# A four-layer graph neural network with attention over 2048 nodes

A Trainium2 kernel in raw Bass, and a series of changes to it. Each change is traced through the code, then its result is given.

The kernel runs a stack of graph layers on a 2048 by 256 feature array `x` and a dense adjacency, in 16 row blocks of 128 partitions. In the first phase 32 half row blocks of the adjacency pass through six `slots`; ScalarE writes the fp16 high part into `nat`, VectorE writes the low part, and the tensor engine sums degrees. The same loop interleaves layer-0 work: `h0_relu` makes `hrelu`, `h0_transposes` turns it in PSUM, `h0_high` and `h0_low` split it into `h0_t`, and `h0_products` multiplies by the split weight. Later phases reuse the bytes of one arena and the eight PSUM banks. Each engine has its own instruction stream, and counting semaphores such as `nat_lo_done`, `h0_t_ps` and `h0_lo_done` order the engines against each other.

## The inputs

The reference program's inputs, by name, type and shape:

~~~text
x: float32 [2048, 256]
adj: float32 [2048, 2048]
L0_gnn_weight: float32 [256, 256]
L0_gnn_bias: float32 [256]
L2_gnn_W: float32 [256, 1024]
L2_gnn_a: float32 [4, 512, 1]
L3_gnn_weight: float32 [256, 256]
~~~

## The kernel

This version passes the check below. Parts that the changes do not touch are left out, as marked.

~~~python
from contextlib import ExitStack
import concourse.bass as bass
from concourse import mybir
F32 = mybir.dt.float32
F16 = mybir.dt.float16
ALU = mybir.AluOpType
ACT = mybir.ActivationFunctionType
AX_X = mybir.AxisListType.X
RMAX = bass.bass_isa.ReduceOp.max
P = 128
KB = 1024
ADJ_SCALE = 256.0
H_SCALE = 16.0
W_SCALE = 16.0
P_SCALE = 4096.0
LN_EPS = 1e-5
NORM_EPS = 1e-12
SLOPE = 0.01
def gnn_stack(nc, x_d, adj_d, w0_d, b0_d, w2_d, a2_d, w3_d, out_d):
    N, D = x_d.shape
    NB = N // P
    DC = D // P
    HEADS = a2_d.shape[0]
    HD = HEADS * D
    DE = D + 1
    DS = D + 2
    QB = 4
    NQ = NB // QB
    HALF = N // 2
    HBK = NB // 2
    TG = 4
    SLOTS = 6
    HALVES = 2 * NB
    XP = NB // 4
# ... lines 35 to 37 left out
    at_dram = nc.dram_tensor("adj_t_parts", (NB, P, 2 * N), F16, kind="Internal").ap()
    e_dram = nc.dram_tensor("exp_adj_t", (NB, NB, P, P), F32, kind="Internal").ap()
    u_dram = nc.dram_tensor("u_rows", (NB, HEADS, P), F32, kind="Internal").ap()
    with ExitStack() as ctx:
        def sb(name, shape, dt):
            return ctx.enter_context(nc.sbuf_tensor(name, shape, dt))
        def sem(name):
            return ctx.enter_context(nc.semaphore(name))
        x = sb("x", [P, NB, D], F32)
        ident = sb("ident", [P, P], F32)
        ident16 = sb("ident16", [P, P], F16)
        ones16 = sb("ones16", [P, P], F16)
        row_pair = sb("row_pair", [P, 2, D], F32)
        bias = row_pair[:, 0, :]
# ... lines 52 to 76 left out
        ARENA = 184 * KB + 512
        arena = sb("arena", [P, ARENA // 4], F32)
        def view(off, shape, dt):
            size = 4 if dt == F32 else 2
            n = 1
            for s in shape:
                n *= s
            words = (n * size + 3) // 4
            v = arena[:, off // 4:off // 4 + words]
            if dt == F16:
                v = v.bitcast(F16)
            if len(shape) == 1:
                return v
            names = " ".join("abcd"[:len(shape)])
            return v.rearrange(f"p ({names}) -> p {names}", **{"abcd"[k]: s for k, s in enumerate(shape)})
        nat = view(0, [NB, 2, NB, P], F16)
        G0 = 128 * KB
        g_hi = view(G0, [NB, D], F16)
        g_lo = view(G0 + 8 * KB, [NB, D], F16)
        w0_f = view(G0, [DC, D], F32)
        w0_hi = view(G0 + 2 * KB, [DC, D], F16)
        w0_lo = view(G0 + 3 * KB, [DC, D], F16)
        w3_f = view(G0 + 4 * KB, [DC, D], F32)
        w3_s = view(G0 + 6 * KB, [DC, D], F16)
        hrelu = view(G0 + 8 * KB, [2, D], F32)
        h0_t = view(G0 + 10 * KB, [2, 2 * DC, P], F16)
        H1 = 144 * KB
        hw = view(H1, [NB, D], F32)
        h1_hi = view(H1, [NB, DS], F16)
        h1_lo = view(H1 + NB * DS * 2, [NB, D], F16)
        STG = 162 * KB
        stage = view(STG, [4, HALF], F32)
        slots = [view(STG + 4 * KB * k, [HALF], F32) for k in range(5)] + [view(G0 + 12 * KB, [HALF], F32)]
        LN = 178 * KB
        ln_relu = view(LN, [2, D], F32)
        nat_max = view(LN + 2 * KB, [N], F16)
        HT = HEADS * NB * DS * 2
        H2T = 2 * HT + 48 * KB
        at = view(0, [2, 2, NB, P], F16)
        mask = view(16 * KB, [2, NB, P], F16)
        e_out = view(24 * KB, [2, NB, P], F32)
        w2_f = view(56 * KB, [DC, HD], F32)
        a_bc = view(64 * KB, [HEADS * 2 * D], F32)
        wa_junk = view(LN + 2 * KB, [D], F32)
        h2_hi = view(74 * KB, [2, D], F16)
        h2_lo = view(75 * KB, [2, D], F16)
        h2_t = view(H2T, [2 * DC, N], F16)
        w2_hi = view(H2T + 16 * KB, [DC, HD], F16)
        w2_lo = view(H2T + 20 * KB, [DC, HD], F16)
        ht_hi = view(0, [HEADS, NB, DS], F16)
        ht_lo = view(HT, [HEADS, NB, DS], F16)
        PR = 2 * HT
        prob = view(PR, [4, QB * P], F32)
        p_hi = view(PR + 8 * KB, [4, QB * P], F16)
        p_lo = view(PR + 12 * KB, [4, QB * P], F16)
        U = PR + 16 * KB
        u_bc = view(U, [HEADS, N], F32)
        RING3 = U + 32 * KB
        at3 = view(RING3, [4, 2, NB, P], F16)
        ba_loop = view(RING3 + 24 * KB, [QB, D], F16)
        bat_loop = view(RING3 + 26 * KB, [2, 2 * DC, P], F16)
        ba_tail = view(RING3 + 40 * KB, [QB, D], F16)
        bat_tail = view(RING3 + 42 * KB, [2, 2 * DC, P], F16)
        head_out = view(RING3 + 28 * KB, [QB, D], F32)
        xw = view(RING3 + 32 * KB, [NB, D], F16)
        up_t = view(RING3 + 32 * KB, [P], F32)
        e_in = view(RING3 + 40 * KB, [NB, QB * P], F32)
        EARLY = 4
        DINV_PIECES = ((0, 1), (1, 4), (4, 9), (9, NB))
        def row_slot(t):
            return 2 + (4 * t) // 3
        ps = ctx.enter_context(nc.psum_tensor("ps", [P, 8, 512], F32))
        def ps16(bank):
            return ps[:, bank, :].bitcast(F16)
        x_in = [sem(f"x_in{p}") for p in range(4)]
        w0_in = sem("w0_in")
        w3_in = sem("w3_in")
        w2_in = sem("w2_in")
        consts = sem("consts")
        ident_zero = sem("ident_zero")
        slot_in = [sem(f"slot_in{k}") for k in range(SLOTS)]
        half_in = [sem(f"half_in{k}") for k in range(4)]
        nat_hi_done = sem("nat_hi_done")
        nat_lo_done = sem("nat_lo_done")
        deg_done = sem("deg_done")
        max_made = sem("max_made")
        ht_ones = sem("ht_ones")
        sum4 = sem("sum4")
        dv = sem("dv")
        stats_done = sem("stats_done")
        rstd_done = sem("rstd_done")
        w3_signed = sem("w3_signed")
        w3_t_ps = sem("w3_t_ps")
# ... lines 170 to 172 left out
        relu0 = sem("relu0")
        h0_hi_done = sem("h0_hi_done")
        h0_lo_done = sem("h0_lo_done")
        h0_t_ps = sem("h0_t_ps")
        hw_ps = sem("hw_ps")
        hw_done = sem("hw_done")
        shift_done = sem("shift_done")
# ... lines 180 to 253 left out
        def _(sp):
            def load_half(n):
                sp.dma_start(slots[n % SLOTS], adj_rows[n // 2][:, (n % 2) * HALF:(n % 2 + 1) * HALF]
                             ).then_inc(slot_in[n % SLOTS], 16)
            def load_x(p):
                sp.dma_start(x[:, XP * p:XP * p + XP, :], x_rows[:, XP * p:XP * p + XP, :]).then_inc(x_in[p], 16)
# ... lines 260 to 270 left out
            def load_pass2(i, b, first):
                for s in range(2):
                    k = 2 * b + s
                    if first:
                        sp.wait_ge(nat_lo_done, HALVES)
                    else:
                        sp.wait_ge(t_ps, 2 * (4 * (i - 1) + k) + 2)
                    sp.dma_start(stage[:, k, :], adj_rows[2 * i + b][:, s * HALF:(s + 1) * HALF]
                                 ).then_inc(half_in[k], 16)
            def store_block(i, b):
                sp.wait_ge(at_lo_done, 4 * (2 * i + b) + 4)
                sp.dma_start(at_dram[2 * i + b], at[:, b, :, :, :].rearrange("p h j n -> p (h j n)")
                             ).then_inc(at_sent[b], 16)
                sp.wait_ge(e_done, 4 * (2 * i + b) + 4)
                sp.dma_start(e_dram[2 * i + b].rearrange("j p n -> p j n"), e_out[:, b, :, :]
                             ).then_inc(e_sent[b], 16)
# ... lines 287 to 306 left out
            def load_e(q, first):
                for g in range(NB // TG):
                    if not first:
                        sp.wait_ge(p_done, (q - 1) * HEADS * NB + (HEADS - 1) * NB + TG * (g + 1))
                    for j in range(TG):
                        sp.dma_start(e_in[:, TG * g + j, :].rearrange("p (r n) -> p r n", r=QB),
                                     e_q[q, g, j]).then_inc(e_loaded[g], 16)
# ... lines 314 to 327 left out
            def store_out(i, k):
                sp.wait_ge(o_done, 4 * i + k + 1)
                sp.dma_start(out_rows[4 * i + k], x[:, 4 * i + k, :]).then_inc(out_sent, 16)
# ... lines 331 to 340 left out
        def _(pool):
            nc.gpsimd.memset(ident[:, :], 0.0).then_inc(ident_zero, 1)
            nc.gpsimd.memset(ones16[:, :], 1.0).then_inc(consts, 1)
            nc.gpsimd.memset(neg_half[:, :], -0.5).then_inc(consts, 1)
            pool.wait_ge(ident_zero, 1)
# ... lines 346 to 377 left out
            for group in range(NQ * HEADS - 1):
                q = group // HEADS
                pool.wait_ge(head_scaled, (group + 1) * QB)
                nc.gpsimd.dma_start(x[:, QB * q:QB * (q + 1), :], head_out[:, :, :], accum_op=ALU.add
                                    ).then_inc(head_added, 16)
        @block.tensor
        def _(pe):
            mm = nc.tensor.matmul
            pe.wait_ge(consts, 4)
            def turn_w3():
                pe.wait_ge(w3_signed, 1)
                for c in range(DC):
                    for oc in range(DC):
                        ins = nc.tensor.transpose(ps16(5)[:, (c * DC + oc) * P:(c * DC + oc + 1) * P],
                                                  w3_s[:, oc, c * P:(c + 1) * P], ident16[:, :])
                ins.then_inc(w3_t_ps, 1)
            def degrees(n):
                j, s = n // 2, n % 2
                pe.wait_ge(nat_lo_done, n + 1)
                for a in range(s * HBK, (s + 1) * HBK):
                    for part in range(2):
                        ins = mm(ps[:, 4, a:a + 1], nat[:, a, part, j, :], ones16[:, 0:1], start=False,
                                 stop=(j == NB - 1 and part == 1), skip_group_check=True)
                return ins
            def h0_transposes(t):
                b = t % 2
                pe.wait_ge(relu0, t + 1)
                if t >= 2:
                    pe.wait_ge(h0_lo_done, t - 1)
                for c in range(DC):
                    ins = nc.tensor.transpose(ps[:, b, c * P:(c + 1) * P], hrelu[:, b, c * P:(c + 1) * P],
                                              ident[:, :])
                ins.then_inc(h0_t_ps, 1)
            def h0_products(t):
                b = t % 2
                pe.wait_ge(h0_lo_done, t + 1)
                if t == 0:
                    pe.wait_ge(w0_lo_done, 1)
                if t >= 2:
                    pe.wait_ge(hw_done, t - 1)
                n = 0
                for ha, wb in ((0, w0_hi), (0, w0_lo), (1, w0_hi)):
                    for c in range(DC):
                        ins = mm(ps[:, 2 + b, 0:D], h0_t[:, b, ha * DC + c, :], wb[:, c, :],
                                 start=(n == 0), stop=(n == 5))
                        n += 1
                ins.then_inc(hw_ps, 1)
            mm(ps[:, 4, 0:NB], ones16[:, :], zero16[:, :], start=True, stop=False, skip_group_check=True)
            def unread(count):
                for k in range(count):
                    mm(ps[:, 6, :], ones16[:, :], nat[:, 0, 0, 0:4, :], start=True, stop=True)
            for n in range(HALVES):
                for t in range(NB):
                    if row_slot(t) + 3 == n:
                        h0_products(t)
                    if row_slot(t) == n:
                        h0_transposes(t)
                ins = degrees(n)
                if n == SLOTS + 12:
                    turn_w3()
                if HALVES - 5 <= n < HALVES - 1:
                    unread(3)
            ins.then_inc(deg_done, 1)
            unread(6)
            def layer0(i, first, only=(0, 1)):
                for b in only:
                    ib = 2 * i + b
                    if not first:
                        pe.wait_ge(y_taken, 2 * i + b - 1)
                    for j in range(NB):
                        mm(ps[:, 2 + b, 0:D], nat[:, ib, 0, j, :], g_hi[:, j, :], start=(j == 0), stop=False)
                        mm(ps[:, 2 + b, 0:D], nat[:, ib, 0, j, :], g_lo[:, j, :], start=False, stop=False)
                        ins = mm(ps[:, 2 + b, 0:D], nat[:, ib, 1, j, :], g_hi[:, j, :], start=False,
                                 stop=(j == NB - 1))
                    ins.then_inc(y_ps, 1)
            for j in range(NB):
                pe.wait_ge(g_lo_done, j + 1)
                s, e = (j == 0), (j == NB - 1)
                for b in range(2):
                    mm(ps[:, 2 + b, 0:D], nat[:, b, 0, j, :], g_hi[:, j, :], start=s, stop=False)
                    mm(ps[:, 2 + b, 0:D], nat[:, b, 0, j, :], g_lo[:, j, :], start=False, stop=False)
                    ins = mm(ps[:, 2 + b, 0:D], nat[:, b, 1, j, :], g_hi[:, j, :], start=False, stop=e)
                    if e:
                        ins.then_inc(y_ps, 1)
            with nc.tensor.Fori(1, NB // 2 - 1) as i:
                layer0(i, False)
            def transpose_group(i, b, g, first):
# ... lines 465 to 471 left out
                for a in range(TG):
                    jb = TG * g + a
                    ins = nc.tensor.transpose(ps[:, 4 + g % 2, a * P:(a + 1) * P],
                                              stage[:, 2 * b + g // 2, (jb % HBK) * P:(jb % HBK + 1) * P],
                                              ident[:, :])
                ins.then_inc(t_ps, 1)
            def products1(i, b, g, first):
# ... lines 479 to 482 left out
                for a in range(TG):
# ... lines 484 to 490 left out
                    s, e = (j == 0), (j == NB - 1)
                    mm(ps[:, 2 * b, 0:DE], at[:, b, 0, j, :], h1_hi[:, j, 0:DE], start=s, stop=False)
                    mm(ps[:, 2 * b, 0:D], at[:, b, 0, j, :], h1_lo[:, j, :], start=False, stop=False)
                    mm(ps[:, 2 * b, 0:DE], at[:, b, 1, j, :], h1_hi[:, j, 0:DE], start=False, stop=e)
                    mm(ps[:, 2 * b + 1, 0:D], mask[:, b, j, :], h1_lo[:, j, :], start=s, stop=False,
                       skip_group_check=True)
                    ins = mm(ps[:, 2 * b + 1, 0:DE], mask[:, b, j, :], h1_hi[:, j, 0:DE], start=False, stop=e,
                             skip_group_check=True)
                return ins
            def h2_transposes(t, b):
                pe.wait_ge(h2_hi_done, t + 1)
                pe.wait_ge(h2_lo_done, t + 1)
                for part, src in enumerate((h2_hi, h2_lo)):
                    for c in range(DC):
                        ins = nc.tensor.transpose(ps16(6)[:, (part * DC + c) * P:(part * DC + c + 1) * P],
                                                  src[:, b, c * P:(c + 1) * P], ident16[:, :])
                ins.then_inc(h2_t_ps, 1)
            def scores(t):
                pe.wait_ge(h2_t_done, t + 1)
                n = 0
                for ha, wb in ((0, wa_hi), (0, wa_lo), (1, wa_hi)):
                    for c in range(DC):
                        ins = mm(ps[:, 7, bass.ds(t * (2 * HEADS), 2 * HEADS)],
                                 h2_t[:, ha * DC + c, bass.ds(t * P, P)], wb[:, c, :], start=(n == 0),
                                 stop=(n == 5), skip_group_check=True)
                        n += 1
                ins.then_inc(sd_ps, 1)
# ... lines 518 to 598 left out
            def binary_turn(q, pair, bank, ba):
                pe.wait_ge(ba_done, QB * q + 2 * pair + 2)
                for k in range(2 * DC):
                    ins = nc.tensor.transpose(ps16(bank)[:, k * P:(k + 1) * P],
                                              ba[:, 2 * pair + k // DC, (k % DC) * P:(k % DC + 1) * P],
                                              ident16[:, :])
                ins.then_inc(ba_t_ps, 1)
            def binary_product(q, pair, bank, bat):
                pe.wait_ge(ba_t_done, 2 * q + pair + 1)
                for k in range(2 * DC):
                    ins = mm(ps[:, bank, (k // DC) * D:(k // DC + 1) * D], bat[:, pair, k, :],
                             bw_t[:, k % DC, :], start=(k % DC == 0), stop=(k % DC == DC - 1))
                ins.then_inc(xw_ps, 1)
            def quarter(q, first):
                for head in range(HEADS):
                    head_products(q, head, first)
            for q in range(NQ):
                quarter(q, q == 0)
            def layer3_products(k, blocks):
                for j in blocks:
                    mm(ps[:, k, 0:D], at3[:, k, 0, j, :], xw[:, j, :], start=(j == 0), stop=False)
                    ins = mm(ps[:, k, 0:D], at3[:, k, 1, j, :], xw[:, j, :], start=False, stop=(j == NB - 1))
                return ins
            pe.wait_ge(xw_done, 2 * (NQ - 1))
# ... lines 623 to 632 left out
            for k in range(4):
                layer3_products(k, range(NB - QB, NB)).then_inc(o_ps, 1)
            with nc.tensor.Fori(1, NB // 4) as i:
                for k in range(4):
                    pe.wait_ge(at3_in[k], 16 * (i + 1))
                    pe.wait_ge(o_done, 4 * (i - 1) + k + 1)
                    layer3_products(k, range(NB)).then_inc(o_ps, 1)
        @block.scalar
        def _(act):
            copy = ACT.Copy
            def adj_high(n):
                j, s = n // 2, n % 2
                act.wait_ge(slot_in[n % SLOTS], 16 * (n // SLOTS + 1))
                nc.scalar.activation(nat[:, s * HBK:(s + 1) * HBK, 0, j, :],
                                     slots[n % SLOTS].rearrange("p (a n) -> p a n", a=HBK), copy,
                                     scale=ADJ_SCALE).then_inc(nat_hi_done, 1)
            def h0_relu(t):
                if t % XP == 0:
                    act.wait_ge(shift_done, t // XP + 1)
                    act.wait_ge(rstd_done, t // XP + 1)
                if t >= 2:
                    act.wait_ge(h0_t_ps, t - 1)
                nc.scalar.activation(hrelu[:, t % 2, :], x[:, t, :], ACT.Relu, bias=neg_shift[:, t:t + 1],
                                     scale=rstd[:, t:t + 1]).then_inc(relu0, 1)
            def h0_high(t):
                act.wait_ge(h0_t_ps, t + 1)
                if t >= 2:
                    act.wait_ge(hw_ps, t - 1)
                nc.scalar.activation(h0_t[:, t % 2, 0:DC, :].rearrange("p a n -> p (a n)"),
                                     ps[:, t % 2, 0:D], copy).then_inc(h0_hi_done, 1)
            def hw_copy(t):
                act.wait_ge(hw_ps, t + 1)
                nc.scalar.activation(hw[:, t, :], ps[:, 2 + t % 2, 0:D], copy,
                                     scale=1.0 / (H_SCALE * W_SCALE)).then_inc(hw_done, 1)
            for n in range(HALVES):
                adj_high(n)
                if n == 2:
                    act.wait_ge(w0_in, 16)
                    nc.scalar.activation(w0_hi, w0_f, copy, scale=W_SCALE).then_inc(w0_hi_done, 1)
                for t in range(NB):
                    if row_slot(t) + 5 == n:
                        hw_copy(t)
                    if row_slot(t) + 1 == n:
                        h0_high(t)
                    if row_slot(t) - 1 == n:
                        h0_relu(t)
                if n == SLOTS + 14:
                    act.wait_ge(w3_t_ps, 1)
                    nc.scalar.activation(bw_t[:, :, :].rearrange("p c d -> p (c d)"), ps16(5)[:, 0:DC * D], copy
                                         ).then_inc(w3_t_done, 1)
            act.wait_ge(hw_done, NB)
            act.wait_ge(hw_ps, NB)
            for t in range(NB):
                for piece, (lo, hi) in enumerate(DINV_PIECES):
                    if t == lo:
                        act.wait_ge(dinv_done, piece + 1)
                nc.scalar.activation(g_hi[:, t, :], hw[:, t, :], copy,
                                     scale=dinv_in[:, t:t + 1]).then_inc(g_hi_done, 1)
            def h1_high(i, b):
                act.wait_ge(relu1, 2 * i + b + 1)
                act.wait_ge(rs1, 2 * i + b + 1)
                nc.scalar.activation(h1_hi[:, 2 * i + b, 0:D], ln_relu[:, b, :], copy,
                                     scale=rstd[:, bass.ds(2 * i + b, 1)]).then_inc(h1_hi_done, 1)
            with nc.scalar.Fori(0, NB // 2 - 1) as i:
                for b in range(2):
                    h1_high(i, b)
            def adj_t_group(i, b, g, first):
                n = 4 * (2 * i + b) + g
                act.wait_ge(t_ps, n + 1)
                if g == 0 and not first:
                    act.wait_ge(l1_ps, 2 * i + b - 1)
                    act.wait_ge(at_sent[b], 16 * i)
                    act.wait_ge(e_sent[b], 16 * i)
                nc.scalar.activation(at[:, b, 0, TG * g:TG * g + TG, :].rearrange("p j n -> p (j n)"),
                                     ps[:, 4 + g % 2, :], copy, scale=ADJ_SCALE).then_inc(at_hi_done, 1)
                nc.scalar.activation(e_out[:, b, TG * g:TG * g + TG, :].rearrange("p j n -> p (j n)"),
                                     ps[:, 4 + g % 2, :], ACT.Exp, bias=amax[:, 2:3]).then_inc(e_done, 1)
            def h2_high(t, b):
                act.wait_ge(relu2, t + 1)
                act.wait_ge(rs2, t + 1)
                nc.scalar.activation(h2_hi[:, b, :], ln_relu[:, b, :], copy,
                                     scale=row_n[:, b, 7:8]).then_inc(h2_hi_done, 1)
            def h2_turned(t):
                act.wait_ge(h2_t_ps, t + 1)
                nc.scalar.activation(h2_t[:, :, bass.ds(t * P, P)],
                                     ps16(6)[:, 0:2 * DC * P].rearrange("p (a n) -> p a n", a=2 * DC), copy
                                     ).then_inc(h2_t_done, 1)
            act.wait_ge(amax_neg, 1)
            act.wait_ge(y_ps, NB - 3)
            for b in range(2):
                for g in (2 * b, 2 * b + 1):
                    adj_t_group(0, 0, g, True)
                h1_high(NB // 2 - 1, b)
            for g in range(NB // TG):
                adj_t_group(0, 1, g, True)
            act.wait_ge(w2_in, 32)
            act.wait_ge(y_ps, NB)
            nc.scalar.activation(w2_hi, w2_f, copy, scale=W_SCALE).then_inc(w2_hi_done, 1)
            def layer1(i):
                for b in range(2):
                    for g in range(NB // TG):
                        adj_t_group(i, b, g, False)
                        if g == 2:
                            h2_high(2 * i + b - 2, b)
                    h2_turned(2 * i + b - 2)
# ... lines 738 to 752 left out
            def ht_high(i):
                for b in range(2):
                    t = 2 * i + b
                    for h in range(HEADS):
                        act.wait_ge(ht_ps, 2 * t + h // 2 + 1)
                        nc.scalar.activation(ht_hi[:, h, t, 0:D],
                                             ps[:, 2 * b + h // 2, (h % 2) * D:(h % 2 + 1) * D], copy,
                                             scale=vp_j[:, t, h:h + 1]).then_inc(ht_hi_done, 1)
# ... lines 761 to 765 left out
            act.wait_ge(ut_ps, 1)
            nc.scalar.activation(up_t[0:HEADS * NB, :], ps[0:HEADS * NB, 4, 0:P], copy).then_inc(ut_done, 1)
            with nc.scalar.Fori(1, NB // 2 - 2) as i:
                ht_high(i)
            for pair in range(2):
                for j in (2 * pair, 2 * pair + 1):
                    act.wait_ge(p_done, j + 1)
                    nc.scalar.activation(p_hi[:, j, :], prob[:, j, :], copy).then_inc(p_hi_done, 1)
                ht_high(NB // 2 - 2 + pair)
            def scale_head(group, b, r):
                if r == 0:
                    act.wait_ge(inv_done, group + 1)
                    if group > 0:
                        act.wait_ge(head_added, 16 * group)
                nc.scalar.activation(head_out[:, r, :], ps[:, 4 * b + r, 0:D], copy,
                                     scale=inv_l[:, b, r:r + 1]).then_inc(head_scaled, 1)
            def hold(r, k):
                nc.scalar.activation(held_act[:, 2 * r + k:2 * r + k + 1], neg_half[:, 0:1], copy)
# ... lines 784 to 802 left out
            def binary_turned(q, pair, bat, bank=0):
                act.wait_ge(ba_t_ps, 2 * q + pair + 1)
                nc.scalar.activation(bat[:, pair, :, :].rearrange("p k n -> p (k n)"),
                                     ps16(bank + pair)[:, 0:2 * DC * P], copy).then_inc(ba_t_done, 1)
            def binary_out(q, pair, bank=2):
                act.wait_ge(xw_ps, 2 * q + pair + 1)
                nc.scalar.activation(xw[:, QB * q + 2 * pair:QB * q + 2 * pair + 2, :].rearrange("p t d -> p (t d)"),
                                     ps[:, bank + pair, :], copy, scale=1.0 / ADJ_SCALE).then_inc(xw_done, 1)
            def head_high(q, hp, b, first, norms=False, turns=False):
                head = 2 * hp + b
                group = q * HEADS + head
                for j in range(EARLY if first else 0, NB):
                    step = group * NB + j
                    act.wait_ge(p_done, step + 1)
                    if not (first and j < 4):
                        act.wait_ge(p_used, step - 3)
                    nc.scalar.activation(p_hi[:, j % 4, :], prob[:, j % 4, :], copy).then_inc(p_hi_done, 1)
                    if not first and 4 <= j < 4 + QB:
                        scale_head(group - 1, 1 - b, j - 4)
# ... lines 822 to 845 left out
        def _(dve):
            v = nc.vector
            made = [0]
            def hold(k):
                v.memset(held[:, k:k + 1], 0.0)
            def link(ins):
                made[0] += 1
                ins.then_inc(dv, 1)
                dve.wait_ge(dv, made[0])
            def sign_w3():
                dve.wait_ge(w3_in, 32)
                link(v.tensor_scalar(w3_s, w3_f, 0.0, None, ALU.is_lt))
                v.scalar_tensor_tensor(w3_s, w3_f, 0.0, w3_s, ALU.is_gt, ALU.subtract).then_inc(w3_signed, 1)
            def x_stats(p):
                dve.wait_ge(x_in[p], 16)
                for t in range(XP * p, XP * p + XP):
                    ins = v.bn_stats(stats[:, t, :], x[:, t, :])
                link(ins)
                for t in range(XP * p, XP * p + XP):
                    ins = v.bn_aggr(mean_var[:, t, :], stats[:, t, :])
                link(ins)
                v.tensor_scalar(var_eps[:, XP * p:XP * p + XP], mean_var[:, XP * p:XP * p + XP, 1], LN_EPS,
                                H_SCALE ** -2, ALU.add, ALU.mult).then_inc(stats_done, 1)
            def x_shift(p):
                dve.wait_ge(rstd_done, p + 1)
                v.scalar_tensor_tensor(neg_shift[:, XP * p:XP * p + XP], mean_var[:, XP * p:XP * p + XP, 0], -1.0,
                                       rstd[:, XP * p:XP * p + XP], ALU.mult, ALU.mult).then_inc(shift_done, 1)
            def adj_low(n):
                j, s = n // 2, n % 2
                dve.wait_ge(nat_hi_done, n + 1)
                v.scalar_tensor_tensor(nat[:, s * HBK:(s + 1) * HBK, 1, j, :],
                                       slots[n % SLOTS].rearrange("p (a n) -> p a n", a=HBK), ADJ_SCALE,
                                       nat[:, s * HBK:(s + 1) * HBK, 0, j, :], ALU.mult, ALU.subtract
                                       ).then_inc(nat_lo_done, 1)
            def h0_low(t):
                dve.wait_ge(h0_hi_done, t + 1)
                v.tensor_tensor(h0_t[:, t % 2, DC:2 * DC, :].rearrange("p a n -> p (a n)"), ps[:, t % 2, 0:D],
                                h0_t[:, t % 2, 0:DC, :].rearrange("p a n -> p (a n)"), ALU.subtract
                                ).then_inc(h0_lo_done, 1)
            for p in range(4):
                x_stats(p)
            for n in range(HALVES):
                adj_low(n)
                if n in (0, 1):
                    x_shift(2 * n)
                    x_shift(2 * n + 1)
                if n == 4:
                    dve.wait_ge(w0_hi_done, 1)
                    v.scalar_tensor_tensor(w0_lo, w0_f, W_SCALE, w0_hi, ALU.mult, ALU.subtract
                                           ).then_inc(w0_lo_done, 1)
                if n == SLOTS + 11:
                    sign_w3()
                for t in range(NB):
                    if row_slot(t) + 2 == n:
                        h0_low(t)
            dve.wait_ge(deg_done, 1)
            v.tensor_scalar(deg[:, :], ps[:, 4, 0:NB], 2.0 ** -16, None, ALU.mult).then_inc(deg_copied, 1)
            dve.wait_ge(hw_done, NB)
            for t in range(NB):
                dve.wait_ge(g_hi_done, t + 1)
                v.scalar_tensor_tensor(g_lo[:, t, :], hw[:, t, :], dinv_in[:, t:t + 1], g_hi[:, t, :],
                                       ALU.mult, ALU.subtract).then_inc(g_lo_done, 1)
            dve.wait_ge(dinv_done, len(DINV_PIECES))
            v.tensor_scalar(dinv_out[:, :], dinv_in[:, :], 2.0 ** -16, None, ALU.mult).then_inc(dinv_scaled, 1)
# ... lines 910 to 914 left out
            def h1_low(t, b):
                dve.wait_ge(h1_hi_done, t + 1)
                v.scalar_tensor_tensor(h1_lo[:, t, :], ln_relu[:, b, :], rstd[:, bass.ds(t, 1)],
                                       h1_hi[:, t, 0:D], ALU.mult, ALU.subtract).then_inc(h1_lo_done, 1)
            def layer0(t, b, maxima, first=False):
                if maxima:
                    for m in range(2):
                        dve.wait_ge(max_made, 2 * t + m + 1)
                        v.tensor_tensor(nat_max, nat_max,
                                        nat[:, 2 * t + m, 0, :, :].rearrange("p a n -> p (a n)"), ALU.max
                                        ).then_inc(max_made, 1)
                v.tensor_tensor(x[:, t, :], x[:, t, :], bias, ALU.add).then_inc(dl, 1)
                dve.wait_ge(dl, CHAIN0 * t + 1)
                dve.wait_ge(y_ps, t + 1)
                v.scalar_tensor_tensor(x[:, t, :], ps[:, 2 + b, 0:D], dinv_out[:, bass.ds(t, 1)], x[:, t, :],
                                       ALU.mult, ALU.add).then_inc(y_taken, 1)
                if not first:
                    h1_low(t - 1, 1 - b)
                dve.wait_ge(y_taken, t + 1)
                hold(0 + 2 * (b % 2))
                v.bn_stats(stats[:, b, :], x[:, t, :]).then_inc(dl, 1)
                dve.wait_ge(dl, CHAIN0 * t + 2)
                hold(1 + 2 * (b % 2))
                v.bn_aggr(mean_var[:, b, :], stats[:, b, :]).then_inc(dl, 1)
                dve.wait_ge(dl, CHAIN0 * t + 3)
                v.tensor_scalar(var_eps[:, bass.ds(t, 1)], mean_var[:, b, 1:2], LN_EPS, H_SCALE ** -2,
                                ALU.add, ALU.mult).then_inc(ve1, 1)
                v.tensor_scalar(ln_relu[:, b, :], x[:, t, :], mean_var[:, b, 0:1], 0.0, ALU.subtract,
                                ALU.max).then_inc(relu1, 1)
            def w2_a(c, heads):
                for h in heads:
                    for side in range(2):
                        k = side * HEADS + h
                        link(v.tensor_tensor_reduce(wa_junk, w2_f[:, c, h * D:(h + 1) * D],
                                                    a_bc[:, (2 * h + side) * D:(2 * h + side + 1) * D],
                                                    W_SCALE, 0.0, ALU.mult, ALU.add, wa[:, c, k:k + 1]))
            layer0(0, 0, True, True)
            layer0(1, 1, True)
            with nc.vector.Fori(1, NB // 4) as i:
# ... lines 954 to 964 left out
            link(v.tensor_copy(wa_hi[:, :, :], wa[:, :, :]))
            v.tensor_tensor(wa_lo[:, :, :], wa[:, :, :], wa_hi[:, :, :], ALU.subtract).then_inc(wa_done, 1)
            dve.wait_ge(amax_all, 1)
            v.tensor_scalar(amax[:, 2:3], amax[:, 1:2], -1.0 / ADJ_SCALE, None, ALU.mult).then_inc(amax_neg, 1)
            def adj_t_group(i, b, g):
                n = 4 * (2 * i + b) + g
                dve.wait_ge(e_done, n + 1)
                v.scalar_tensor_tensor(at[:, b, 1, TG * g:TG * g + TG, :].rearrange("p j n -> p (j n)"),
                                       ps[:, 4 + g % 2, :], ADJ_SCALE,
                                       at[:, b, 0, TG * g:TG * g + TG, :].rearrange("p j n -> p (j n)"),
                                       ALU.mult, ALU.subtract).then_inc(at_lo_done, 1)
                v.tensor_scalar(mask[:, b, TG * g:TG * g + TG, :].rearrange("p j n -> p (j n)"),
                                ps[:, 4 + g % 2, :], 0.0, None, ALU.is_gt).then_inc(mask_done, 1)
# ... lines 978 to 983 left out
            def after(t, k, ins):
                ins.then_inc(dm, 1)
                dve.wait_ge(dm, CHAIN1 * t + k)
            def row_counts(t, b):
                rn = row_n[:, b, :]
                dve.wait_ge(l1_ps, t + 1)
                v.tensor_scalar(rn[:, 0:1], ps[:, 2 * b + 1, D:DE], NORM_EPS ** 2, None, ALU.max
                                ).then_inc(n_done, 1)
                v.tensor_scalar(rn[:, 2:3], ps[:, 2 * b, D:DE], 1.0 / ADJ_SCALE, None, ALU.mult).then_inc(dm, 1)
# ... lines 993 to 1006 left out
            def row_norm(t, b):
                rn = row_n[:, b, :]
                dve.wait_ge(l1_taken, t + 1)
                hold(0 + 2 * (b % 2))
                after(t, 7, v.bn_stats(stats[:, b, :], x[:, t, :]))
                hold(1 + 2 * (b % 2))
                after(t, 8, v.bn_aggr(mean_var[:, b, :], stats[:, b, :]))
                v.tensor_scalar(rn[:, 6:7], mean_var[:, b, 1:2], LN_EPS, H_SCALE ** -2, ALU.add, ALU.mult
                                ).then_inc(ve2, 1)
                v.tensor_scalar(ln_relu[:, b, :], x[:, t, :], mean_var[:, b, 0:1], 0.0, ALU.subtract, ALU.max
                                ).then_inc(relu2, 1)
            def h2_low(t, b):
                dve.wait_ge(h2_hi_done, t + 1)
                v.scalar_tensor_tensor(h2_lo[:, b, :], ln_relu[:, b, :], row_n[:, b, 7:8], h2_hi[:, b, :],
                                       ALU.mult, ALU.subtract).then_inc(h2_lo_done, 1)
            def layer1(i, b, low):
                steps = (row_counts, row_sums, row_norm, h2_low)
                for g in range(NB // TG):
                    if low and g < 1:
                        row_counts(2 * i + b - 2, b)
                    adj_t_group(i, b, g)
                    if low and g < 3:
                        steps[g + 1](2 * i + b - 2, b)
            layer1(0, 1, False)
            dve.wait_ge(w2_hi_done, 1)
            v.scalar_tensor_tensor(w2_lo, w2_f, W_SCALE, w2_hi, ALU.mult, ALU.subtract).then_inc(w2_lo_done, 1)
            with nc.vector.Fori(1, NB // 2) as i:
                for b in range(2):
# ... lines 1035 to 1046 left out
            dmax_bc = dmax[:, 1:2, :].broadcast_to([P, NB, HEADS])
            v.tensor_tensor(w_j[:, :, :], sd[:, :, HEADS:2 * HEADS], dmax_bc, ALU.subtract).then_inc(d_shift, 1)
            link(v.tensor_tensor(up_i[:, :, :], sd[:, :, 0:HEADS], dmax_bc, ALU.add))
            v.tensor_scalar(up_i[:, :, :], up_i[:, :, :], 0.0, None, ALU.max).then_inc(up_arg, 1)
# ... lines 1051 to 1058 left out
            v.scalar_tensor_tensor(ht_lo[:, :, :, D], vp_cols, H_SCALE * W_SCALE, ht_hi[:, :, :, D],
                                   ALU.mult, ALU.subtract).then_inc(ht_ones, 1)
            def numerators(q, h, j, step):
                if h == 0 and j % TG == 0:
                    dve.wait_ge(e_loaded[j // TG], 16 * TG * (q + 1))
                v.scalar_tensor_tensor(prob[:, j % 4, :], u_bc[:, h, q * (QB * P):(q + 1) * (QB * P)],
                                       w_j[:, j, h:h + 1], e_in[:, j, :], ALU.max, ALU.mult).then_inc(p_done, 1)
            def low_part(j, step):
                dve.wait_ge(p_hi_done, step + 1)
                v.tensor_tensor(p_lo[:, j % 4, :], prob[:, j % 4, :], p_hi[:, j % 4, :], ALU.subtract
                                ).then_inc(p_lo_done, 1)
            def ht_low(i):
                for b in range(2):
                    for h in range(HEADS):
                        n = HEADS * (2 * i + b) + h
                        if h % 2 == 0:
                            dve.wait_ge(ht_hi_done, n + 2)
                        v.scalar_tensor_tensor(ht_lo[:, h, 2 * i + b, 0:D],
                                               ps[:, 2 * b + h // 2, (h % 2) * D:(h % 2 + 1) * D],
                                               vp_j[:, 2 * i + b, h:h + 1], ht_hi[:, h, 2 * i + b, 0:D],
                                               ALU.mult, ALU.subtract).then_inc(ht_lo_done, 1)
            with nc.vector.Fori(0, NB // 2 - 2) as i:
                ht_low(i)
# ... lines 1082 to 1088 left out
            def head_inverse(group, b):
                dve.wait_ge(p_used, (group + 1) * NB)
                v.tensor_scalar(inv_l[:, b, :], ps[:, 4 * b:4 * b + QB, D], float(HEADS), None, ALU.mult
                                ).then_inc(sum4, 1)
                dve.wait_ge(sum4, group + 1)
                v.reciprocal(inv_l[:, b, :], inv_l[:, b, :]).then_inc(inv_done, 1)
# ... lines 1095 to 1122 left out
_INS = ["x", "adj", "L0_gnn_weight", "L0_gnn_bias", "L2_gnn_W", "L2_gnn_a", "L3_gnn_weight"]
_OUT = ((2048, 256), "float32")
def kernel(**inputs):
# ... lines 1126 to 1131 left out
    for name in _INS:
        a = _np.ascontiguousarray(inputs[name])
        arrays[f"in_{name}_dram"] = a
        args.append(nc.dram_tensor(f"in_{name}_dram", a.shape, _mybir.dt.from_np(a.dtype),
                                   kind="ExternalInput").ap())
    args.append(nc.dram_tensor("out_dram", _OUT[0], _mybir.dt.from_np(_np.dtype(_OUT[1])),
# ... lines 1138 to 1142 left out
~~~

## The check

Each version is built for the chip and then run in the instruction-level simulator with its race detector on. The run must end, and the outputs must be finite and agree with the reference within bounds. A version can fail by a data race (a PSUM bank conflict among them), a semaphore race, a deadlock, NaN or inf, wrong values, a read of memory that it has not written, or a refusal by the build. The simulator fills memory that was never written with NaN and refuses most reads of bytes that still belong to an earlier tile.

## Change 1, to the kernel above

~~~diff
--- before.py
+++ after.py
@@ -425,7 +425,7 @@
             mm(ps[:, 4, 0:NB], ones16[:, :], zero16[:, :], start=True, stop=False, skip_group_check=True)
             def unread(count):
                 for k in range(count):
-                    mm(ps[:, 6, :], ones16[:, :], nat[:, 0, 0, 0:4, :], start=True, stop=True)
+                    mm(ps[:, 7, :], ones16[:, :], nat[:, 0, 0, 0:4, :], start=True, stop=True)
             for n in range(HALVES):
                 for t in range(NB):
                     if row_slot(t) + 3 == n:
~~~

The matmuls of `unread`, whose results nothing uses, now write PSUM bank 7 instead of bank 6, with the same operands. Two things are to be checked: whether bank 7 of `ps` holds no value still needed at any call of `unread`, and whether every later group in bank 7, such as that of `scores`, starts correctly over what `unread` leaves there.

With `HALVES` = 32, `unread(3)` runs at halves 27 to 30 and `unread(6)` after the loop. Up to there the other tensor instructions write banks 0 and 1 in `h0_transposes`, 2 and 3 in `h0_products`, 4 in `degrees` and 5 in `turn_w3`. `h0_high`, `h0_low`, `hw_copy` and the copies into `bw_t` and `deg` read those same six banks. `scores` uses bank 7 later on the same queue, behind `pe.wait_ge(h2_t_done, t + 1)`. Bank 7 therefore holds nothing needed when `unread` writes it.

Each `scores` group is six matmuls into 128 partitions, the first with `start=(n == 0)`. The Trainium skill's page "PSUM — Partial Sum Buffer" says that such a first matmul clears the written bits of the whole bank over the quadrants it writes and overwrites its own columns. Matmuls complete in program order, so the sums of `unread` are never added to. Successive groups use separate columns and close one after another; clearing bits leaves the earlier scores in place.

Verdict: it passes the check.

Result: the version passed the check.

## Change 2, to the kernel above

~~~diff
--- before.py
+++ after.py
@@ -425,7 +425,8 @@
             mm(ps[:, 4, 0:NB], ones16[:, :], zero16[:, :], start=True, stop=False, skip_group_check=True)
             def unread(count):
                 for k in range(count):
-                    mm(ps[:, 6, :], ones16[:, :], nat[:, 0, 0, 0:4, :], start=True, stop=True)
+                    mm(ps[:, 7, :].rearrange("p (a n) -> p a n", a=4), ones16[:, :], nat[:, 0:4, 0, 0, :],
+                       start=True, stop=True)
             for n in range(HALVES):
                 for t in range(NB):
                     if row_slot(t) + 3 == n:
~~~

The matmuls of `unread` now write PSUM bank 7 through a four-way view and stream `nat[:, 0:4, 0, 0, :]` in place of `nat[:, 0, 0, 0:4, :]`. Two things are to be checked: whether the four `nat` blocks named are written and waited for before every call of `unread`, and whether bank 7 of `ps` is free of needed values whenever `unread` runs.

`nat[:, 0:4, 0, 0, :]` names column blocks 0 to 3, part 0, row block 0. `adj_high(0)` has `j` = 0 and `s` = 0, so its output `nat[:, s * HBK:(s + 1) * HBK, 0, j, :]` covers column blocks 0 to 7 and fills all four at once. The earliest `unread` is at half 27, behind `pe.wait_ge(nat_lo_done, n + 1)` in `degrees(27)`, a count of 28. The first of those counts comes from `adj_low(0)`, which itself waited for `nat_hi_done` of 1. The operand is complete before every call.

Four blocks of 128 columns are 512 fp32 values, exactly the 2 KiB of bank 7. Up to `unread(6)` the other tensor instructions write banks 0 to 5: `h0_transposes` 0 and 1, `h0_products` 2 and 3, `degrees` 4, `turn_w3` 5. `scores` follows on the same queue, and the `start=(n == 0)` of each group clears the bank's written bits and overwrites its columns. No value of `unread` enters a sum.

Verdict: it passes the check.

Result: the version passed the check.

## Change 3, on top of change 1

~~~diff
--- before.py
+++ after.py
@@ -98,8 +98,8 @@
         w0_lo = view(G0 + 3 * KB, [DC, D], F16)
         w3_f = view(G0 + 4 * KB, [DC, D], F32)
         w3_s = view(G0 + 6 * KB, [DC, D], F16)
-        hrelu = view(G0 + 8 * KB, [2, D], F32)
-        h0_t = view(G0 + 10 * KB, [2, 2 * DC, P], F16)
+        hrelu = view(160 * KB, [2, D], F32)
+        h0_t = view(G0 + 8 * KB, [3, 2 * DC, P], F16)
         H1 = 144 * KB
         hw = view(H1, [NB, D], F32)
         h1_hi = view(H1, [NB, DS], F16)
@@ -142,6 +142,7 @@
         up_t = view(RING3 + 32 * KB, [P], F32)
         e_in = view(RING3 + 40 * KB, [NB, QB * P], F32)
         EARLY = 4
+        H0_BANK = (0, 1, 6)
         DINV_PIECES = ((0, 1), (1, 4), (4, 9), (9, NB))
         def row_slot(t):
             return 2 + (4 * t) // 3
@@ -400,12 +401,12 @@
                                  stop=(j == NB - 1 and part == 1), skip_group_check=True)
                 return ins
             def h0_transposes(t):
-                b = t % 2
                 pe.wait_ge(relu0, t + 1)
-                if t >= 2:
-                    pe.wait_ge(h0_lo_done, t - 1)
+                if t >= 3:
+                    pe.wait_ge(h0_lo_done, t - 2)
                 for c in range(DC):
-                    ins = nc.tensor.transpose(ps[:, b, c * P:(c + 1) * P], hrelu[:, b, c * P:(c + 1) * P],
+                    ins = nc.tensor.transpose(ps[:, H0_BANK[t % 3], c * P:(c + 1) * P],
+                                              hrelu[:, t % 2, c * P:(c + 1) * P],
                                               ident[:, :])
                 ins.then_inc(h0_t_ps, 1)
             def h0_products(t):
@@ -418,10 +419,12 @@
                 n = 0
                 for ha, wb in ((0, w0_hi), (0, w0_lo), (1, w0_hi)):
                     for c in range(DC):
-                        ins = mm(ps[:, 2 + b, 0:D], h0_t[:, b, ha * DC + c, :], wb[:, c, :],
+                        ins = mm(ps[:, 2 + b, 0:D], h0_t[:, t % 3, ha * DC + c, :], wb[:, c, :],
                                  start=(n == 0), stop=(n == 5))
                         n += 1
                 ins.then_inc(hw_ps, 1)
+            for k in range(50):
+                mm(ps[:, 7, 0:P], ones16[:, :], ones16[:, :], start=True, stop=True)
             mm(ps[:, 4, 0:NB], ones16[:, :], zero16[:, :], start=True, stop=False, skip_group_check=True)
             def unread(count):
                 for k in range(count):
@@ -435,8 +438,8 @@
                 ins = degrees(n)
                 if n == SLOTS + 12:
                     turn_w3()
-                if HALVES - 5 <= n < HALVES - 1:
-                    unread(3)
+                if 2 <= n < HALVES - 1:
+                    unread(2)
             ins.then_inc(deg_done, 1)
             unread(6)
             def layer0(i, first, only=(0, 1)):
@@ -656,10 +659,10 @@
                                      scale=rstd[:, t:t + 1]).then_inc(relu0, 1)
             def h0_high(t):
                 act.wait_ge(h0_t_ps, t + 1)
-                if t >= 2:
-                    act.wait_ge(hw_ps, t - 1)
-                nc.scalar.activation(h0_t[:, t % 2, 0:DC, :].rearrange("p a n -> p (a n)"),
-                                     ps[:, t % 2, 0:D], copy).then_inc(h0_hi_done, 1)
+                if t >= 3:
+                    act.wait_ge(hw_ps, t - 2)
+                nc.scalar.activation(h0_t[:, t % 3, 0:DC, :].rearrange("p a n -> p (a n)"),
+                                     ps[:, H0_BANK[t % 3], 0:D], copy).then_inc(h0_hi_done, 1)
             def hw_copy(t):
                 act.wait_ge(hw_ps, t + 1)
                 nc.scalar.activation(hw[:, t, :], ps[:, 2 + t % 2, 0:D], copy,
@@ -879,8 +882,9 @@
                                        ).then_inc(nat_lo_done, 1)
             def h0_low(t):
                 dve.wait_ge(h0_hi_done, t + 1)
-                v.tensor_tensor(h0_t[:, t % 2, DC:2 * DC, :].rearrange("p a n -> p (a n)"), ps[:, t % 2, 0:D],
-                                h0_t[:, t % 2, 0:DC, :].rearrange("p a n -> p (a n)"), ALU.subtract
+                v.tensor_tensor(h0_t[:, t % 3, DC:2 * DC, :].rearrange("p a n -> p (a n)"),
+                                ps[:, H0_BANK[t % 3], 0:D],
+                                h0_t[:, t % 3, 0:DC, :].rearrange("p a n -> p (a n)"), ALU.subtract
                                 ).then_inc(h0_lo_done, 1)
             for p in range(4):
                 x_stats(p)
~~~

The change relocates `hrelu`, gives `h0_t` and the layer-0 transposes three slots and banks, adds 50 opening matmuls, and calls `unread(2)` from half 2 on. Two things are to be checked: whether the waits in `h0_transposes` and `h0_high` protect each bank and `h0_t` slot until its last reader finishes, and whether all of `nat[:, 0, 0, 0:4, :]` is written before each `unread`.

`h0_transposes(t)` writes bank `H0_BANK[t % 3]` and from `t` = 3 waits for `h0_lo_done` of `t - 2`, the count that `h0_low(t - 3)`, the bank's last reader, gives. `h0_high(t)` rewrites slot `t % 3` of `h0_t` after `hw_ps` of `t - 2`, the end of `h0_products(t - 3)`, that slot's last reader. Both waits cover a distance of three.

`unread` streams `nat[:, 0, 0, 0:4, :]`, which is column block 0, row blocks 0 to 3. `adj_high(n)` writes row block `n // 2`, and its column block 0 only at even `n`, so the four blocks come from halves 0, 2, 4 and 6. The first `unread(2)` follows `degrees(2)`, which waits for `nat_lo_done` of 3.

On ScalarE `adj_high(6)` stands behind `h0_high(1)`, placed at half 4 because `row_slot(1)` = 3. That call waits for `h0_t_ps` of 2, given by `h0_transposes(1)` at half 3, after this `unread` on the in-order tensor matmuls. Row block 3 is therefore never-written memory when the matmul reads it.

Verdict: it reads memory that it has not written, or goes out of bounds.

Result: the version read memory that it had not written, or went out of bounds.

~~~text
RuntimeError: Attempt to read data for sbuf tensor arena (id: 36) accessed memory that's partially uninitialized
~~~

## Change 4, to the kernel above

~~~diff
--- before.py
+++ after.py
@@ -98,8 +98,8 @@
         w0_lo = view(G0 + 3 * KB, [DC, D], F16)
         w3_f = view(G0 + 4 * KB, [DC, D], F32)
         w3_s = view(G0 + 6 * KB, [DC, D], F16)
-        hrelu = view(G0 + 8 * KB, [2, D], F32)
-        h0_t = view(G0 + 10 * KB, [2, 2 * DC, P], F16)
+        hrelu = view(160 * KB, [2, D], F32)
+        h0_t = view(G0 + 8 * KB, [3, 2 * DC, P], F16)
         H1 = 144 * KB
         hw = view(H1, [NB, D], F32)
         h1_hi = view(H1, [NB, DS], F16)
~~~

The change moves the view `hrelu` to 160 KB in the arena and makes `h0_t` three slots starting at `G0 + 8 * KB`. Two things are to be checked: whether `hrelu` shares no bytes with data live at the same time, such as `hw`, `stage` or `h1_lo`, and whether `h0_t` stays clear of the sixth entry of `slots` and of live `g_lo` data.

`hw` starts at 144 KB and takes 16 * 256 * 4 bytes, ending at 160 KB. `hrelu` takes 2 KB, from 160 to 162 KB, where `stage` and the first of `slots` begin. `h1_lo` starts 8256 bytes above 144 KB and takes 8192, so the last 64 bytes of its block 15 lie over `hrelu`. `h1_low(15)` writes them. Earlier on the VectorE queue `h0_low(15)` waited for `h0_hi_done` of 16, and `h0_high(15)` waited for `h0_t_ps` of 16, when the transposes have finished reading `hrelu`. The later `e_in` holds values that ScalarE makes in `adj_t_group`, after `h0_high(15)` on its queue. No live bytes are shared.

`h0_t` now takes 3 * 4 * 128 * 2 = 3072 bytes, `G0` + 8 KB to `G0` + 11 KB, below the sixth slot at `G0 + 12 * KB`. Its users still index it by `t % 2`, inside the first 2 KB. `g_lo` covers the same bytes, but its first write follows `dve.wait_ge(hw_done, NB)`. The sixteenth count comes from `hw_copy(15)`, behind `hw_ps` of 16, when `h0_products(15)` has made the last read of `h0_t`.

Verdict: it passes the check.

Result: the version passed the check.

## Change 5, on top of change 4

~~~diff
--- before.py
+++ after.py
@@ -142,6 +142,7 @@
         up_t = view(RING3 + 32 * KB, [P], F32)
         e_in = view(RING3 + 40 * KB, [NB, QB * P], F32)
         EARLY = 4
+        H0_BANK = (0, 1, 6)
         DINV_PIECES = ((0, 1), (1, 4), (4, 9), (9, NB))
         def row_slot(t):
             return 2 + (4 * t) // 3
@@ -418,14 +419,17 @@
                 n = 0
                 for ha, wb in ((0, w0_hi), (0, w0_lo), (1, w0_hi)):
                     for c in range(DC):
-                        ins = mm(ps[:, 2 + b, 0:D], h0_t[:, b, ha * DC + c, :], wb[:, c, :],
+                        ins = mm(ps[:, 2 + b, 0:D], h0_t[:, t % 3, ha * DC + c, :], wb[:, c, :],
                                  start=(n == 0), stop=(n == 5))
                         n += 1
                 ins.then_inc(hw_ps, 1)
+            for k in range(50):
+                mm(ps[:, 7, 0:P], ones16[:, :], ones16[:, :], start=True, stop=True)
             mm(ps[:, 4, 0:NB], ones16[:, :], zero16[:, :], start=True, stop=False, skip_group_check=True)
             def unread(count):
                 for k in range(count):
-                    mm(ps[:, 6, :], ones16[:, :], nat[:, 0, 0, 0:4, :], start=True, stop=True)
+                    mm(ps[:, 7, :].rearrange("p (a n) -> p a n", a=4), ones16[:, :], nat[:, 0:4, 0, 0, :],
+                       start=True, stop=True)
             for n in range(HALVES):
                 for t in range(NB):
                     if row_slot(t) + 3 == n:
@@ -435,8 +439,8 @@
                 ins = degrees(n)
                 if n == SLOTS + 12:
                     turn_w3()
-                if HALVES - 5 <= n < HALVES - 1:
-                    unread(3)
+                if 2 <= n < HALVES - 1:
+                    unread(2)
             ins.then_inc(deg_done, 1)
             unread(6)
             def layer0(i, first, only=(0, 1)):
@@ -656,10 +660,10 @@
                                      scale=rstd[:, t:t + 1]).then_inc(relu0, 1)
             def h0_high(t):
                 act.wait_ge(h0_t_ps, t + 1)
-                if t >= 2:
-                    act.wait_ge(hw_ps, t - 1)
-                nc.scalar.activation(h0_t[:, t % 2, 0:DC, :].rearrange("p a n -> p (a n)"),
-                                     ps[:, t % 2, 0:D], copy).then_inc(h0_hi_done, 1)
+                if t >= 3:
+                    act.wait_ge(hw_ps, t - 2)
+                nc.scalar.activation(h0_t[:, t % 3, 0:DC, :].rearrange("p a n -> p (a n)"),
+                                     ps[:, H0_BANK[t % 3], 0:D], copy).then_inc(h0_hi_done, 1)
             def hw_copy(t):
                 act.wait_ge(hw_ps, t + 1)
                 nc.scalar.activation(hw[:, t, :], ps[:, 2 + t % 2, 0:D], copy,
@@ -879,8 +883,9 @@
                                        ).then_inc(nat_lo_done, 1)
             def h0_low(t):
                 dve.wait_ge(h0_hi_done, t + 1)
-                v.tensor_tensor(h0_t[:, t % 2, DC:2 * DC, :].rearrange("p a n -> p (a n)"), ps[:, t % 2, 0:D],
-                                h0_t[:, t % 2, 0:DC, :].rearrange("p a n -> p (a n)"), ALU.subtract
+                v.tensor_tensor(h0_t[:, t % 3, DC:2 * DC, :].rearrange("p a n -> p (a n)"),
+                                ps[:, H0_BANK[t % 3], 0:D],
+                                h0_t[:, t % 3, 0:DC, :].rearrange("p a n -> p (a n)"), ALU.subtract
                                 ).then_inc(h0_lo_done, 1)
             for p in range(4):
                 x_stats(p)
~~~

The change puts `h0_products`, `h0_high` and `h0_low` on three-way indices, adds 50 opening matmuls, and has `unread` stream `nat[:, 0:4, 0, 0, :]` into bank 7 from half 2. Two things are to be checked: whether `h0_transposes` writes, for every `t`, the bank that `h0_high` and `h0_low` read, and whether the `nat` blocks are written before each `unread`.

`h0_transposes(t)` keeps `b = t % 2` and writes `ps[:, b, c * P:(c + 1) * P]`, so `t` = 0, 1, 2 go to banks 0, 1, 0. `h0_high(t)` and `h0_low(t)` read `H0_BANK[t % 3]`, which is 0, 1, 6. After its wait for `h0_t_ps` of 3, `h0_high(2)` copies `ps[:, 6, 0:D]`.

By then the tensor queue cannot have passed `h0_transposes(3)` at half 6: it needs `relu0` of 4, and `h0_relu(3)` stands behind `h0_high(2)` on ScalarE. The instructions ahead of that point write bank 7 in the opening matmuls and `unread`, bank 4 in `degrees`, banks 0 and 1 in the transposes, and banks 2 and 3 in `h0_products(0)` and `h0_products(1)`. Bank 6 has received nothing. `h0_low(2)` names the same bank but waits for `h0_hi_done` of 3, so it comes later.

The `nat` blocks are in order: `adj_high(0)` fills all four, and `degrees(2)` waits for `nat_lo_done` of 3 before the first `unread(2)`. The failure is the read of unwritten PSUM in `h0_high(2)`.

Verdict: it reads memory that it has not written, or goes out of bounds.

Result: the version read memory that it had not written, or went out of bounds.

~~~text
RuntimeError: Attempt to read data for psum tensor ps (id: 1) accessed memory that's uninitialized
~~~
